# A change to a kernel

A Trainium2 kernel in raw Bass. Each change is traced through the code before it is run; then its result is given, and at the end why.

## The inputs

The reference program's inputs, by name, type and shape:

~~~text
x: float32 [4, 128, 128, 128]
L0_conv_ln0_g: float32 [128]
L0_conv_ln0_b: float32 [128]
L0_conv_ln1_g: float32 [128]
L0_conv_ln1_b: float32 [128]
L0_conv_ln2_g: float32 [128]
L0_conv_ln2_b: float32 [128]
L0_conv_W_out: float32 [128, 128]
L0_conv_W_whiten: float32 [128, 128]
L0_conv_W_key: float32 [512, 128]
L0_conv_W_recep: float32 [128, 128]
L0_conv_W_value: float32 [128, 512]
L0_ffn_gate_w: float32 [64, 128]
L0_ffn_gate_b: float32 [64]
L0_ffn_weight1: float32 [64, 129, 512]
L0_ffn_weight2: float32 [64, 513, 128]
~~~

## The kernel

This version passes the check below. Parts that the changes do not touch are left out, as marked.

~~~python
from contextlib import ExitStack
import concourse.bass as bass
from concourse import mybir
F32 = mybir.dt.float32
F32R = mybir.dt.float32r
U32 = mybir.dt.uint32
ALU = mybir.AluOpType
ACT = mybir.ActivationFunctionType
AX = mybir.AxisListType
P = 128
BATCH, TOKENS = 4, 128 * 128
HALF = 512
UNIT = 2 * HALF
GROUPS = UNIT // P
PAIR_UNITS = TOKENS // HALF
UNITS = BATCH // 2 * PAIR_UNITS
HID = 512
CHUNKS = HID // P
EXPERTS, TOPK, FFN = 64, 8, 512
FC = FFN // P
# ... lines 21 to 27 stand in the diff
for _name, _n in (("g0", P), ("b0", P), ("w_out", P), ("w_whiten", P), ("w_key", HID), ("w_recep", P),
                  ("w_value", HID), ("gate_w", EXPERTS), ("g1", 1), ("b1", 1), ("g2", 1), ("b2", 1),
                  ("gate_b", 1), ("ffn_b1", EXPERTS * FC), ("ffn_b2", EXPERTS)):
    COL[_name] = (_at, _at + _n)
    _at += _n
COLS = _at
# ... lines 34 to 40 stand in the diff
        def sb(name, shape, dt=F32):
            return ctx.enter_context(nc.sbuf_tensor(name, shape, dt))
        def sem(name):
            return ctx.enter_context(nc.semaphore(name))
        C = sb("constants", [P, COLS])
# ... lines 46 to 49 left out
        w_lo = sb("w_key_recep_lo", [P, HID + P], F32R)
        w_gate = sb("w_gate_centred", [P, EXPERTS])
        centre = sb("centre", [P, P])
        bias_kr = sb("bias_key_recep", [P, CHUNKS + 1])
        g_half = sb("minus_half", [P, 2 * TOPK])
# ... lines 55 to 77 stand in the diff
        sm = [sb(f"sums{n}", [P, GROUPS, 2]) for n in range(4)]
        df = [sb(f"diffs{n}", [P, GROUPS]) for n in range(4)]
        va = [sb(f"var{n}", [P, GROUPS]) for n in range(4)]
        neg_mean = [sb(f"neg_mean{n}", [P, GROUPS]) for n in range(2)] + [None, None]
        shift1 = sb("shift1", [P, GROUPS])
        rstd = [sb(f"rstd{n}", [P, GROUPS]) for n in range(4)]
        mx = sb("unit_max8", [P, 2, TOPK])
        mi = sb("unit_index8", [P, 2, TOPK], U32)
        neg = sb("unit_neg_max", [P, 2])
# ... lines 87 to 93 stand in the diff
        v8 = sb("top_values", [P, 2, TOPK])
        pos = sb("top_pos", [P, 2, TOPK], U32)
        posf = sb("top_pos_f", [P, 2, TOPK])
        seq = sb("top_token", [P, 2 * TOPK])
        rows_t = sb("row_parts", [P, 4, 2 * TOPK], U32)
# ... lines 99 to 110 left out
        g_rstd = sb("g_rstd", [P, 2 * TOPK])
        pooled = sb("pooled", [P, 2, 2, P])
        pooled_t = sb("pooled_chan", [P, BATCH, EXPERTS])
        hpre = sb("expert_pre", [P, 2, FC * FG * BATCH])
        hact = sb("expert_hidden", [P, 2, FC * FG * BATCH])
# ... lines 116 to 136 stand in the diff
        fold_mm, fold_raw, fold_bias, fold_ready = sem("fold_mm"), sem("fold_raw"), sem("fold_bias"), sem("fold_ready")
        iota_ready = sem("iota_ready")
        stats_ready = [sem(f"stats_ready{n}") for n in range(4)]
        ln_steps = [sem(f"ln_steps{n}") for n in range(4)]
        z_ready = [sem(f"z_ready{n}") for n in range(4)]
        t0_steps = sem("t0_steps")
        z1_turned, y1_ready, tanh_ready, silu_ready = sem("z1_turned"), sem("y1_ready"), sem("tanh_ready"), sem("silu_ready")
        att_done, t1_ready, res_ready = sem("att_done"), sem("t1_ready"), sem("res_ready")
        z2_turned, y2_ready, y2_lo_ready = sem("z2_turned"), sem("y2_ready"), sem("y2_lo_ready")
        fold_centre, fold_mm2, fold_lo = sem("fold_centre"), sem("fold_mm2"), sem("fold_lo")
        up_copied, up_turned, down_copied = sem("up_copied"), sem("up_turned"), sem("down_copied")
        recep_done, recep_ready = sem("recep_done"), sem("recep_ready")
        key_done, relu_done, value_done = sem("key_done"), sem("relu_done"), sem("value_done")
        sq_done = sem("sq_done")
        rk_ready, rk_turned, x1_ready = sem("rk_ready"), sem("rk_turned"), sem("x1_ready")
        z3_turned, tn_ready = sem("z3_turned"), sem("tn_ready")
        gate_done, lg_ready = sem("gate_done"), sem("lg_ready")
        max_ready, index_ready, neg_ready, exp_ready, cand_kept = (
            sem("max_ready"), sem("index_ready"), sem("neg_ready"), sem("exp_ready"), sem("cand_kept"))
        pick, negm_ready, emax_ready, den_ready = sem("pick"), sem("negm_ready"), sem("emax_ready"), sem("den_ready")
        rows_ready, gathered, probs_ready = sem("rows_ready"), sem("gathered"), sem("probs_ready")
        g_stats_ready, g_ln, pooling, pool_turned = sem("g_stats_ready"), sem("g_ln"), sem("pooling"), sem("pool_turned")
        pooled_ready, up_done, pre_ready, gelu_ready, down_done = (
            sem("pooled_ready"), sem("up_done"), sem("pre_ready"), sem("gelu_ready"), sem("down_done"))
        rowb_ready, row_turned, row_copied = sem("rowb_ready"), sem("row_turned"), sem("row_copied")
        ffnt_ready, ffn_turned, ffno_ready, added_done, final_ready, scattered = (
            sem("ffnt_ready"), sem("ffn_turned"), sem("ffno_ready"), sem("added_done"), sem("final_ready"), sem("scattered"))
# ... lines 164 to 201 stand in the diff
                    wait(sp, x1_ready, b)
# ... lines 203 to 216 stand in the diff
            tt(out=sums, in0=stat[:, :, 1:3], in1=stat[:, :, 4:6], op=ALU.add).then_inc(s, 1)
            tt(out=diff, in0=stat[:, :, 1], in1=stat[:, :, 4], op=ALU.subtract).then_inc(s, 1)
            base(2)
            tt(out=diff, in0=diff, in1=diff, op=ALU.mult).then_inc(s, 1)
            ts(var, sums[:, :, 1], scale / P, eps, ALU.mult, ALU.add).then_inc(s, 1)
            if neg_mu is not None:
                ts(neg_mu, sums[:, :, 0], -0.5, None, ALU.mult).then_inc(s, 1)
                n = 6
            base(3)
            tt(out=diff, in0=diff, in1=quarter, op=ALU.mult).then_inc(s, 1)
            base(n)
            tt(out=var, in0=var, in1=diff, op=ALU.add).then_inc(s, 1)
            base(n + 1)
            tt(out=rs, in0=var, in1=exponent, op=ALU.pow).then_inc(s, 1)
            if shift is not None:
                base(n + 2)
                tt(out=shift, in0=neg_mu, in1=rs, op=ALU.mult).then_inc(s, 1)
        @block.gpsimd
        def _(pool):
            def ln(n, u):
                wait(pool, stats_ready[n], u)
                wait(pool, z_ready[n], at(u, -1))
                ln_on_pool(pool, ln_steps[n], lambda k: wait(pool, ln_steps[n], u, LN_STEPS[n], k),
                           st[n][:, :, :], sm[n][:, :, :], df[n][:, :], va[n][:, :],
# ... lines 241 to 270 stand in the diff
                nc.gpsimd.memset(g_quarter[:, n, :], LN[n][0] / 4).then_inc(pool_const, 1)
            pool.wait_ge(pool_const, 4)
            nc.gpsimd.affine_select(out=ident[:, :], in_=ident[:, :], compare_op=ALU.not_equal, fill=1.0, base=0,
                                    pattern=[[-1, P]], channel_multiplier=1).then_inc(pool_const, 1)
            nc.gpsimd.iota(iota_i[:, 0, :], pattern=[[1, CAND]], base=0, channel_multiplier=0).then_inc(pool_const, 1)
            nc.gpsimd.iota(iota_i[:, 1, :], pattern=[[HALF, PAIR_UNITS], [0, TOPK]], base=0,
# ... lines 277 to 281 left out
            run_steps(pool, step)
            for par in range(2):
                pool.wait_ge(x1_stored[par], 16 * (UNITS // 2))
            for q in range(2):
                pool.wait_ge(rows_ready, q + 1)
                for k in range(TOPK):
                    nc.gpsimd.indirect_dma_start(
                        out=picked[:, q * TOPK + k, :], out_offset=None, in_=out.rearrange("u p (g c) -> (u p g) c", c=P),
                        in_offset=bass.IndirectOffsetOnAxis(ap=rows[:, q * TOPK + k:q * TOPK + k + 1], axis=0)
# ... lines 291 to 294 left out
            for q in range(2):
                pool.wait_ge(final_ready, q + 1)
                for k in range(TOPK):
                    if q or k:
                        pool.wait_ge(scattered, 16 * (q * TOPK + k))
                    nc.gpsimd.indirect_dma_start(
                        out=out.rearrange("u p (g c) -> (u p g) c", c=P),
                        out_offset=bass.IndirectOffsetOnAxis(ap=rows[:, q * TOPK + k:q * TOPK + k + 1], axis=0),
# ... lines 303 to 305 left out
        def _(act):
            def relu(i, ch):
                wait(act, key_done, i, CHUNKS, ch + 1)
                wait(act, value_done, at(i, -1), CHUNKS, ch + 1)
                nc.scalar.activation(hid[:, ch, :], kps[ch % 2][:, :], ACT.Relu,
                                     bias=bias_kr[:, ch:ch + 1]).then_inc(relu_done, 1)
            def square(i, ch):
# ... lines 313 to 345 stand in the diff
                    for g in range(GROUPS):
# ... lines 347 to 369 stand in the diff
            nc.scalar.activation(hid[:, 0, HID:HID + P], kps[0][:, HID:HID + P], ACT.Copy).then_inc(fold_raw, 1)
            nc.scalar.activation(hid[:, 1, 0:HID + P], kps[0][:, 0:HID + P], ACT.Identity,
                                 scale=col("g2")).then_inc(fold_raw, 1)
            nc.scalar.activation(w_out[:, :], col("w_out"), ACT.Copy, scale=0.5).then_inc(fold_ready, 1)
            act.wait_ge(fold_bias, 1)
            nc.scalar.activation(bias_kr[:, 0:CHUNKS], ms[:, 0:CHUNKS], ACT.Copy).then_inc(fold_ready, 1)
            nc.scalar.activation(bias_kr[:, CHUNKS:CHUNKS + 1], ms[:, CHUNKS:CHUNKS + 1], ACT.Copy,
                                 scale=0.5).then_inc(fold_ready, 1)
            act.wait_ge(fold_mm2, 1)
            nc.scalar.activation(w_kr[:, :], kps[1][:, 0:HID + P], ACT.Copy).then_inc(fold_ready, 1)
            nc.scalar.activation(w_hi[:, :], kps[1][:, 0:HID + P], ACT.Copy).then_inc(fold_ready, 1)
            nc.scalar.activation(w_gate[:, :], kv[:, 0:EXPERTS], ACT.Copy).then_inc(fold_ready, 1)
            act.wait_ge(fold_ready, 6)
            run_steps(act, step)
            act.wait_ge(cand_kept, 2 * UNITS)
            act.wait_ge(negm_ready, 1)
            for q in range(2):
                nc.scalar.activation(
                    e_max[:, q, :], cval[:, q * CAND:(q + 1) * CAND].rearrange("p (u k) -> p u k", k=TOPK)[:, :, 0],
                    ACT.Exp, bias=neg_m[:, q:q + 1]).then_inc(emax_ready, 1)
                nc.scalar.activation(prob[:, q, :], v8[:, q, :], ACT.Exp, bias=neg_m[:, q:q + 1]).then_inc(emax_ready, 1)
            for q in range(2):
                act.wait_ge(row_turned, q + 1)
                nc.scalar.activation(row_all[:, q, :], kps[q][:, :], ACT.Copy).then_inc(row_copied, 1)
            def copy_up(g):
# ... lines 395 to 397 left out
                nc.scalar.activation(up_sb[:, g % 2, :], kv[:, HALF * (g % 2):HALF * (g % 2 + 1)],
                                     ACT.Copy).then_inc(up_copied, 1)
            copy_up(0)
            for g in range(LOTS):
                if g + 1 < LOTS:
                    copy_up(g + 1)
                act.wait_ge(pre_ready, g + 1)
                if g >= 2:
                    act.wait_ge(down_done, g - 1)
                nc.scalar.activation(hact[:, g % 2, :], hpre[:, g % 2, :], ACT.Gelu).then_inc(gelu_ready, 1)
        @block.vector
        def _(dve):
            ts, tt, stt = nc.vector.tensor_scalar, nc.vector.tensor_tensor, nc.vector.scalar_tensor_tensor
            def stats(n, src, u):
                for g in range(GROUPS):
                    last = nc.vector.bn_stats(st[n][:, g, :], src[:, g, :])
# ... lines 414 to 483 stand in the diff
            tt(w_lo[:, :], w_kr[:, :], w_hi[:, :].bitcast(F32), ALU.subtract).then_inc(fold_lo, 1)
            run_steps(dve, step)
            count = [0]
            def then(ins):
# ... lines 488 to 490 left out
            dve.wait_ge(cand_kept, 2 * UNITS)
            dve.wait_ge(exp_ready, UNITS)
            dve.wait_ge(iota_ready, 1)
            then(ts(half_bit[:, :], half_bit[:, :], 6, 2, ALU.logical_shift_right, ALU.logical_shift_left))
# ... lines 495 to 498 left out
            ts(neg_m[:, :], v8[:, :, 0], -1.0, None, ALU.mult).then_inc(negm_ready, 1)
            nc.vector.max_index(pos[:, 0, :], v8[:, 0, :], vals[0])
            tt(idxs, idxs, iota_f[:, 1:2, :].to_broadcast([P, 2, CAND]), ALU.add)
            then(nc.vector.max_index(pos[:, 1, :], v8[:, 1, :], vals[1]))
            then(nc.vector.tensor_copy(posf[:, :, :], pos[:, :, :]))
            for q in range(2):
                for k in range(TOPK):
                    last = stt(out=junk2[q][:, k * CAND:(k + 1) * CAND], in0=iota_f[:, 0, :], scalar=posf[:, q, k:k + 1], in1=idxs[:, q, :],
                               op0=ALU.is_equal, op1=ALU.mult, accum_out=seq[:, q * TOPK + k:q * TOPK + k + 1])
# ... lines 508 to 510 left out
            ts(r[:, 1, :], r[:, 0, :], 9, 10, ALU.logical_shift_right, ALU.logical_shift_left)
            ts(r[:, 2, :], r[:, 0, :], P - 1, 3, ALU.bitwise_and, ALU.logical_shift_left)
            then(ts(r[:, 3, :], r[:, 0, :], 7, 3, ALU.logical_shift_right, ALU.bitwise_and))
            tt(r[:, 1, :], r[:, 1, :], r[:, 2, :], ALU.bitwise_or)
            then(tt(r[:, 3, :], r[:, 3, :], half_bit[:, :], ALU.bitwise_or))
            then(tt(r[:, 1, :], r[:, 1, :], r[:, 3, :], ALU.bitwise_or))
            for q in range(2):
                w = slice(q * TOPK, (q + 1) * TOPK)
                ts(rows[:, w], r[:, 1, w], q * 2 * TOKENS, None, ALU.bitwise_or).then_inc(rows_ready, 1)
            dve.wait_ge(rows_ready, 2)
            then(nc.vector.tensor_copy(rowsf[:, :], rows[:, :]))
            for q in range(2):
                dve.wait_ge(emax_ready, 2 * q + 2)
                then(stt(out=junk[:, q * PAIR_UNITS:(q + 1) * PAIR_UNITS], in0=e_max[:, q, :], scalar=1.0,
                         in1=csum[:, q * PAIR_UNITS:(q + 1) * PAIR_UNITS], op0=ALU.mult, op1=ALU.mult,
                         accum_out=den[:, q:q + 1]))
# ... lines 527 to 551 left out
            nc.vector.tensor_copy(pooled_t[:, :, :].rearrange("p b e -> p (b e)"), ms[:, 0:2 * P]).then_inc(pooled_ready, 1)
            def add_share(q, k):
                if k == 0:
                    dve.wait_ge(row_copied, q + 1)
                dst = part if k else share[:, q, :]
# ... lines 557 to 560 left out
            b1 = col("ffn_b1").rearrange("p (g e f) -> p g f e", g=LOTS, e=FG)
            for g in range(LOTS):
# ... lines 563 to 566 left out
                tt(hpre[:, g % 2, :].rearrange("p (f e b) -> p f e b", f=FC, e=FG),
                   kps[0][:, HALF * (g % 2):HALF * (g % 2 + 1)].rearrange("p (f e r) -> p f e r", f=FC, e=FG)[:, :, :, 0:BATCH],
                   b1[:, g, :, :][:, :, :, None].to_broadcast([P, FC, FG, BATCH]), ALU.add).then_inc(pre_ready, 1)
            half = LOTS // 2
            for n, src in enumerate((kps[1], ms)):
                dve.wait_ge(down_done, half * (n + 1))
                nc.vector.tensor_copy(down_sb[:, n * half:(n + 1) * half, :].rearrange("p g c -> p (g c)"),
                                      src[:, :]).then_inc(down_copied, 1)
            dve.wait_ge(ffn_turned, 1)
            for n, src in enumerate((kv, kps[0])):
                for b in range(BATCH):
                    last = tt(ffn_t[:, b, n * half * FG:(n + 1) * half * FG].rearrange("p (g e) -> p g e", e=FG),
                              src[:, :].rearrange("p (g e r) -> p g e r", e=FG, r=32)[:, :, :, b],
                              col("ffn_b2")[:, n * half * FG:(n + 1) * half * FG].rearrange("p (g e) -> p g e", e=FG),
                              ALU.add)
            last.then_inc(ffnt_ready, 1)
            dve.wait_ge(ffn_turned, 2)
            nc.vector.tensor_copy(ffn_o[:, :, :].rearrange("p q c -> p (q c)"), ms[:, 0:2 * P]).then_inc(ffno_ready, 1)
            for q in range(2):
                dve.wait_ge(added_done, q + 1)
                tt(final[:, q * TOPK:(q + 1) * TOPK, :].rearrange("p k c -> p (k c)"),
                   picked[:, q * TOPK:(q + 1) * TOPK, :].rearrange("p k c -> p (k c)"), kps[q][:, :],
                   ALU.add).then_inc(final_ready, 1)
        @block.tensor
        def _(pe):
            mm, turn = nc.tensor.matmul, nc.tensor.transpose
            def turn_all(src, done):
                for g in range(GROUPS):
                    last = turn(ms[:, g * P:(g + 1) * P], src(g), ident[:, :])
                last.then_inc(done, 1)
            def project(dst, i, w, first):
                for n, (wt, y) in enumerate(((w_hi, y2_hi), (w_lo, y2_hi), (w_hi, y2_lo))):
                    if first and n == 2:
                        wait(pe, y2_lo_ready, i)
                    for h in range(2):
                        last = mm(dst[:, h * HALF:(h + 1) * HALF], wt[:, w:w + P],
                                  y[:, i[0] % 2, h * HALF:(h + 1) * HALF], start=(n == 0), stop=(n == 2))
                return last
# ... lines 605 to 679 stand in the diff
            pe.wait_ge(fold_raw, 3)
            for ch in range(CHUNKS + 1):
                last = mm(ms[:, ch:ch + 1], hid[:, 0, ch * P:(ch + 1) * P], col("b2"), start=True, stop=True)
            last.then_inc(fold_bias, 1)
            pe.wait_ge(fold_centre, 1)
            mm(kps[1][:, 0:HID], centre[:, :], hid[:, 1, 0:HID], start=True, stop=True)
            mm(kps[1][:, HID:HID + P], centre[:, :], hid[:, 1, HID:HID + P], start=True, stop=True)
            mm(kv[:, 0:EXPERTS], centre[:, :], col("gate_w"), start=True, stop=True).then_inc(fold_mm2, 1)
            pe.wait_ge(fold_ready, 6)
            pe.wait_ge(fold_lo, 1)
            run_steps(pe, step)
            pe.wait_ge(rowb_ready, 1)
            for q in range(2):
                for k in range(TOPK):
                    last = turn(kps[q][:, k * P:(k + 1) * P], row_b[:, q * TOPK + k, :], ident[:, :])
                last.then_inc(row_turned, 1)
            pe.wait_ge(pooling, 1)
            for q in range(2):
                last = turn(ms[:, q * P:(q + 1) * P], pooled[:, q, 0, :], ident[:, :])
            last.then_inc(pool_turned, 1)
            pe.wait_ge(pooled_ready, 1)
            def up(g):
                pe.wait_ge(lot_loaded[g % RING], 16 * (g // RING + 1))
                if g >= 2:
# ... lines 704 to 710 stand in the diff
                pe.wait_ge(up_copied, g + 1)
                if g >= 2:
                    pe.wait_ge(pre_ready, g - 1)
                else:
                    pe.wait_ge(row_copied, 2)
                for f in range(FC):
                    o = HALF * (g % 2) + f * P
                    last = turn(kps[0][:, o:o + P], up_sb[:, g % 2, f * P:(f + 1) * P], ident[:, :])
                last.then_inc(up_turned, 1)
            def down(g):
                pe.wait_ge(gelu_ready, g + 1)
                dst, o = (kps[1], ms)[g // (LOTS // 2)], g % (LOTS // 2) * P
                for e in range(FG):
                    for f in range(FC):
# ... lines 725 to 731 stand in the diff
                    up(g)
                if 1 <= g <= LOTS:
                    turn_up(g - 1)
                if g >= 2:
                    down(g - 2)
            pe.wait_ge(pre_ready, LOTS)
            for n, dst in enumerate((kv, kps[0])):
                pe.wait_ge(down_copied, n + 1)
                for g in range(LOTS // 2):
                    last = turn(dst[:, g * P:(g + 1) * P], down_sb[:, n * (LOTS // 2) + g, :], ident[:, :])
            last.then_inc(ffn_turned, 1)
            pe.wait_ge(ffnt_ready, 1)
            for q in range(2):
                last = turn(ms[:, q * P:(q + 1) * P],
# ... lines 746 to 748 left out
            for q in range(2):
                for k in range(TOPK):
                    last = mm(kps[q][:, k * P:(k + 1) * P], share[:, q, k * P:(k + 1) * P], ffn_o[:, q, :],
                              start=True, stop=True)
                last.then_inc(added_done, 1)
def kernel(**inputs):
# ... lines 755 to 758 left out
    t = a["x"].reshape(2, 2, P, PAIR_UNITS, HALF // P, P).transpose(0, 3, 5, 1, 4, 2)
    x = np.ascontiguousarray(t).reshape(UNITS, P, GROUPS * P)
    c = np.empty((P, COLS), np.float32)
    parts = {
        "g0": np.broadcast_to(a["L0_conv_ln0_g"], (P, P)), "b0": np.broadcast_to(a["L0_conv_ln0_b"], (P, P)),
        "w_out": a["L0_conv_W_out"].T, "w_whiten": a["L0_conv_W_whiten"], "w_key": a["L0_conv_W_key"].T,
        "w_recep": a["L0_conv_W_recep"].T,
        "w_value": a["L0_conv_W_value"].T.reshape(CHUNKS, P, P).transpose(1, 0, 2).reshape(P, HID),
        "gate_w": a["L0_ffn_gate_w"].T, "g1": a["L0_conv_ln1_g"][:, None], "b1": a["L0_conv_ln1_b"][:, None],
        "g2": a["L0_conv_ln2_g"][:, None], "b2": a["L0_conv_ln2_b"][:, None],
        "gate_b": np.concatenate([a["L0_ffn_gate_b"]] * 2)[:, None],
        "ffn_b1": a["L0_ffn_weight1"][:, P, :].reshape(EXPERTS, FC, P).transpose(2, 0, 1).reshape(P, EXPERTS * FC),
        "ffn_b2": a["L0_ffn_weight2"][:, FFN, :].T,
    }
    for name, value in parts.items():
# ... lines 774 to 776 left out
    wff = np.concatenate([w1, w2.reshape(LOTS, P, FG * FFN)], axis=2)
# ... lines 778 to 785 left out
~~~

## The check

Each version is built for the chip and then run in the instruction-level simulator with its race detector on. The run must end, and the outputs must be finite and agree with the reference within bounds. A version can fail by a data race, a semaphore race, a deadlock, NaN or inf, wrong values, a read of memory that it has not written, or a refusal by the build. The simulator fills memory that was never written with NaN and refuses most reads of bytes that still belong to an earlier tile.

## Change 1, to the kernel above

~~~diff
--- before.py
+++ after.py
@@ -21,7 +21,8 @@
 FG = 4
 LOTS = EXPERTS // FG
 LOT = FG * (FFN + FC * P)
-RING = 3
+RING = 5
+RING_OWN = 3
 CAND = PAIR_UNITS * TOPK
 _at = 0
 COL = {}
@@ -34,7 +35,9 @@
 LN = {0: (1.0 + 1e-5, 1e-11), 1: (1.0, 1e-5), 2: (1.0, 1e-5), 3: (1.0, 1e-5)}
 MEAN = {0: True, 1: True, 2: False, 3: False}
 LN_STEPS = {0: 8, 1: 9, 2: 7, 3: 7}
-FIRST_LOOP, LAST_LOOP = 5, 60
+UNROLL = 4
+AHEAD, BEHIND = 4, 2
+FIRST_LOOP, LAST_LOOP = 5, 56
 def metaformer_kernel(nc, x, cst, wff, out):
     ctx = ExitStack()
     with ctx:
@@ -55,23 +58,22 @@
         g_quarter = sb("quarter_scale", [P, 2, 2 * TOPK])
         def col(name):
             return C[:, COL[name][0]:COL[name][1]]
-        xt = sb("x_tok", [P, 2, GROUPS, P])
-        z0 = sb("z0_tok", [P, GROUPS, P])
+        xt = sb("x_tok", [P, 4, GROUPS, P])
         t0 = sb("t0_tok", [P, 2, GROUPS, P])
         z1 = sb("z1_tok", [P, GROUPS, P])
-        y1 = sb("y1_chan", [P, UNIT])
-        sl = sb("silu_chan", [P, UNIT])
         t1 = sb("t1_tok", [P, GROUPS, P])
         res = sb("residual_tok", [P, 2, GROUPS, P])
-        z2 = sb("z2_tok", [P, GROUPS, P])
         y2_hi = sb("y2_chan_hi", [P, 2, UNIT], F32R)
         y2_lo = sb("y2_chan_lo", [P, 2, UNIT], F32R)
-        gate_r = sb("recep_tanh_chan", [P, UNIT])
         hid = sb("hidden", [P, CHUNKS, UNIT])
-        rk = sb("rkv_chan", [P, UNIT])
         x1 = sb("x1_tok", [P, 2, GROUPS, P])
-        z3 = sb("z3_tok", [P, GROUPS, P])
-        tn = sb("tn_chan", [P, UNIT])
+        work = sb("work", [P, 2 * LOT])
+        def tok(n):
+            return work[:, n * UNIT:(n + 1) * UNIT].rearrange("p (g c) -> p g c", c=P)
+        def chan(n):
+            return work[:, n * UNIT:(n + 1) * UNIT]
+        z0, z2, z3 = tok(0), tok(1), tok(2)
+        y1, sl, gate_r, rk, tn = chan(3), chan(4), chan(5), chan(6), chan(7)
         lg = sb("logits", [P, HALF])
         ex = sb("exp_scratch", [P, HALF])
         st = [sb(f"stats{n}", [P, GROUPS, 6]) for n in range(4)]
@@ -87,7 +89,8 @@
         cval = sb("cand_values", [P, UNITS * TOPK])
         cidx = sb("cand_index", [P, UNITS * TOPK])
         csum = sb("unit_exp_sums", [P, UNITS])
-        ring = sb("expert_weights", [P, RING, LOT])
+        own = sb("expert_weights", [P, RING_OWN, LOT])
+        ring = [own[:, n, :] for n in range(RING_OWN)] + [work[:, n * LOT:(n + 1) * LOT] for n in range(RING - RING_OWN)]
         iota_i = sb("iota_int", [P, 2, CAND], mybir.dt.int32)
         iota_f = sb("iota_pos_tile", [P, 2, CAND])
         half_bit = sb("half_bit", [P, 2 * TOPK], U32)
@@ -116,21 +119,21 @@
         ffn_t = sb("expert_out_chan", [P, BATCH, EXPERTS])
         ffn_o = sb("expert_out", [P, 2, P])
         junk = ex[:, 0:CAND]
-        junk2 = [t.rearrange("p a g c -> p (a g c)") for t in (xt[:, :, :, :], t0[:, :, :, :])]
+        junk2 = [t.rearrange("p a g c -> p (a g c)") for t in (xt[:, 2:4, :, :], t0[:, :, :, :])]
         picked = hid[:, 0:2, :].rearrange("p a (k c) -> p (a k) c", c=P)
         normed = hid[:, 2:4, :].rearrange("p a (k c) -> p (a k) c", c=P)
-        row_b = xt[:, :, :, :].rearrange("p a g c -> p (a g) c")
+        row_b = xt[:, 0:2, :, :].rearrange("p a g c -> p (a g) c")
         row_all = t0[:, :, :, :].rearrange("p a g c -> p a (g c)")
         share = res[:, :, :, :].rearrange("p a g c -> p a (g c)")
         part = t1[:, :, :].rearrange("p g c -> p (g c)")
         up_sb = z1[:, :, :].rearrange("p (a g) c -> p a (g c)", a=2)
-        down_sb = xt[:, :, :, :].rearrange("p a g c -> p (a g) c")
+        down_sb = xt[:, 2:4, :, :].rearrange("p a g c -> p (a g) c")
         final = x1[:, :, :, :].rearrange("p a g c -> p (a g) c")
         kps = [ctx.enter_context(nc.psum_tensor(f"key{n}", [P, UNIT], F32)) for n in range(2)]
         kv = ctx.enter_context(nc.psum_tensor("kv", [P, UNIT], F32))
         ms = ctx.enter_context(nc.psum_tensor("misc", [P, UNIT], F32))
         cst_loaded = sem("cst_loaded")
-        x_loaded = [sem("x_loaded0"), sem("x_loaded1")]
+        x_loaded = [sem(f"x_loaded{n}") for n in range(4)]
         x1_stored = [sem("x1_stored0"), sem("x1_stored1")]
         lot_loaded = [sem(f"lot_loaded{n}") for n in range(RING)]
         pool_const = sem("pool_const")
@@ -164,38 +167,38 @@
         def at(u, d):
             return (u[0] + d, u[1])
         def num(u):
-            return u[0] if u[1] is None else u[1] * 2 + u[0]
+            return u[0] if u[1] is None else u[1] * UNROLL + u[0]
         def real(u):
             return u[1] is not None or 0 <= u[0] < UNITS
         def wait(eng, s, u, per=1, k=None):
             v = per * u[0] + (per if k is None else k)
             if u[1] is not None:
-                eng.wait_ge(s, u[1] * (2 * per) + v)
+                eng.wait_ge(s, u[1] * (UNROLL * per) + v)
             elif v > 0:
                 eng.wait_ge(s, v)
-        def wait_dma(eng, s, u):
-            v = 16 * (u[0] // 2 + 1)
+        def wait_dma(eng, s, u, n):
+            v = 16 * (u[0] // n + 1)
             if u[1] is not None:
-                eng.wait_ge(s, u[1] * 16 + v)
+                eng.wait_ge(s, u[1] * (16 * UNROLL // n) + v)
             elif v > 0:
                 eng.wait_ge(s, v)
         def run_steps(eng, step):
-            for i in range(-3, FIRST_LOOP):
+            for i in range(-AHEAD, FIRST_LOOP):
                 step((i, None))
-            with eng.Fori(0, (LAST_LOOP - FIRST_LOOP + 1) // 2) as j:
-                step((FIRST_LOOP, j))
-                step((FIRST_LOOP + 1, j))
-            for i in range(LAST_LOOP + 1, UNITS + 2):
+            with eng.Fori(0, (LAST_LOOP - FIRST_LOOP + 1) // UNROLL) as j:
+                for n in range(UNROLL):
+                    step((FIRST_LOOP + n, j))
+            for i in range(LAST_LOOP + 1, UNITS + BEHIND):
                 step((i, None))
         block = ctx.enter_context(nc.Block())
         @block.sync
         def _(sp):
             def load_x(u):
                 if real(u):
-                    wait(sp, res_ready, at(u, -2))
-                    sp.dma_start(xt[:, u[0] % 2, :, :].rearrange("p g c -> p (g c)"),
+                    wait(sp, res_ready, at(u, -4))
+                    sp.dma_start(xt[:, u[0] % 4, :, :].rearrange("p g c -> p (g c)"),
                                  x[bass.ds(num(u), 1), :, :].rearrange("a p n -> (a p) n")
-                                 ).then_inc(x_loaded[u[0] % 2], 16)
+                                 ).then_inc(x_loaded[u[0] % 4], 16)
             def step(i):
                 b = at(i, -1)
                 if real(b):
@@ -203,14 +206,17 @@
                     sp.dma_start(out[bass.ds(num(b), 1), :, :].rearrange("a p n -> (a p) n"),
                                  x1[:, b[0] % 2, :, :].rearrange("p g c -> p (g c)")
                                  ).then_inc(x1_stored[b[0] % 2], 16)
-                load_x(at(i, 3))
+                load_x(at(i, 5))
             sp.dma_start(C[:, :], cst[:, :]).then_inc(cst_loaded, 16)
-            for n in range(RING):
-                sp.dma_start(ring[:, n, :], wff[n, :, :]).then_inc(lot_loaded[n], 16)
+            load_x((0, None))
+            for n in range(RING_OWN):
+                sp.dma_start(ring[n], wff[n, :, :]).then_inc(lot_loaded[n], 16)
             run_steps(sp, step)
-            for g in range(RING, LOTS):
-                sp.wait_ge(down_done, g - RING + 1)
-                sp.dma_start(ring[:, g % RING, :], wff[g, :, :]).then_inc(lot_loaded[g % RING], 16)
+            sp.wait_ge(index_ready, UNITS)
+            for g in range(RING_OWN, LOTS):
+                if g >= RING:
+                    sp.wait_ge(down_done, g - RING + 1)
+                sp.dma_start(ring[g % RING], wff[g, :, :]).then_inc(lot_loaded[g % RING], 16)
         def ln_on_pool(pool, s, base, stat, sums, diff, var, neg_mu, shift, rs, exponent, quarter, scale, eps):
             tt, ts = nc.gpsimd.tensor_tensor, nc.gpsimd.tensor_scalar
             n = 5
@@ -241,30 +247,29 @@
                            neg_mean[n][:, :] if MEAN[n] else None, shift1[:, :] if n == 1 else None, rstd[n][:, :],
                            g_half[:, 0:GROUPS], g_quarter[:, min(n, 1), 0:GROUPS], *LN[n])
             def step(i):
-                d, a, f, b, c = at(i, 3), at(i, 2), at(i, 1), at(i, -1), at(i, -2)
+                d, a, e, b, c = at(i, 4), at(i, 3), at(i, 1), at(i, -1), at(i, -2)
+                if real(e):
+                    ln(2, e)
                 if real(a):
                     wait(pool, z_ready[0], a)
                     wait(pool, t1_ready, at(a, -2))
-                    nc.gpsimd.tensor_tensor(out=z0[:, :, :], in0=z0[:, :, :],
-                                            in1=col("g0")[:, None, :].to_broadcast([P, GROUPS, P]),
+                    nc.gpsimd.tensor_tensor(out=z0, in0=z0, in1=col("g0")[:, None, :].to_broadcast([P, GROUPS, P]),
                                             op=ALU.mult).then_inc(t0_steps, 1)
                     wait(pool, t0_steps, a, 2, 1)
-                    nc.gpsimd.tensor_tensor(out=t0[:, a[0] % 2, :, :], in0=z0[:, :, :],
+                    nc.gpsimd.tensor_tensor(out=t0[:, a[0] % 2, :, :], in0=z0,
                                             in1=col("b0")[:, None, :].to_broadcast([P, GROUPS, P]),
                                             op=ALU.add).then_inc(t0_steps, 1)
+                if real(b):
+                    ln(3, b)
+                if real(a):
+                    ln(1, a)
+                if real(d):
+                    ln(0, d)
                 if real(c):
                     wait(pool, index_ready, c)
                     v = num(c) * TOPK
                     nc.gpsimd.tensor_copy(cval[:, bass.ds(v, TOPK)], mx[:, c[0] % 2, :]).then_inc(cand_kept, 1)
                     nc.gpsimd.tensor_copy(cidx[:, bass.ds(v, TOPK)], mi[:, c[0] % 2, :]).then_inc(cand_kept, 1)
-                if real(a):
-                    ln(1, a)
-                if real(b):
-                    ln(3, b)
-                if real(f):
-                    ln(2, f)
-                if real(d):
-                    ln(0, d)
             nc.gpsimd.memset(ident[:, :], 0.0).then_inc(pool_const, 1)
             nc.gpsimd.memset(g_half[:, :], -0.5).then_inc(pool_const, 1)
             for n in range(2):
@@ -313,33 +318,47 @@
                 wait(act, relu_done, i, CHUNKS, ch + 1)
                 nc.scalar.activation(hid[:, ch, :], hid[:, ch, :], ACT.Square).then_inc(sq_done, 1)
             def step(i):
-                a, f, b, c = at(i, 2), at(i, 1), at(i, -1), at(i, -2)
+                a, f, e, c = at(i, 3), at(i, 2), at(i, 1), at(i, -2)
                 if real(i):
                     relu(i, 0)
+                if real(c):
+                    wait(act, z3_turned, c)
+                    wait(act, gate_done, at(c, -1))
+                    nc.scalar.activation(tn, ms[:, :], ACT.Copy).then_inc(tn_ready, 1)
+                if real(i):
+                    square(i, 0)
+                    relu(i, 1)
+                    square(i, 1)
+                if real(e):
+                    wait(act, z2_turned, e)
+                    wait(act, recep_done, at(e, -2))
+                    wait(act, key_done, at(e, -2), CHUNKS)
+                    nc.scalar.activation(y2_hi[:, e[0] % 2, :], ms[:, :], ACT.Copy).then_inc(y2_ready, 1)
+                if real(i):
+                    relu(i, 2)
+                    square(i, 2)
                 if real(f):
                     wait(act, z1_turned, f)
                     wait(act, silu_ready, at(f, -1))
-                    nc.scalar.activation(y1[:, :], ms[:, :], ACT.Identity, bias=col("b1"),
+                    nc.scalar.activation(y1, ms[:, :], ACT.Identity, bias=col("b1"),
                                          scale=col("g1")).then_inc(y1_ready, 1)
                     wait(act, y1_ready, f)
                     wait(act, att_done, at(f, -1))
-                    nc.scalar.activation(sl[:, :], y1[:, :], ACT.Tanh, scale=0.5).then_inc(tanh_ready, 1)
-                if real(i):
-                    square(i, 0)
-                    relu(i, 1)
+                    nc.scalar.activation(sl, y1, ACT.Tanh, scale=0.5).then_inc(tanh_ready, 1)
+                if real(i):
+                    relu(i, 3)
+                if real(c):
+                    wait(act, gate_done, c)
+                    wait(act, index_ready, at(c, -1))
+                    wait(act, exp_ready, at(c, -1))
+                    nc.scalar.activation(lg[:, :], ms[:, 0:HALF], ACT.Identity,
+                                         bias=col("gate_b")).then_inc(lg_ready, 1)
+                if real(i):
+                    square(i, 3)
                     wait(act, recep_done, i)
                     wait(act, rk_ready, at(i, -1))
-                    nc.scalar.activation(gate_r[:, :], ms[:, :], ACT.Tanh, bias=bias_kr[:, CHUNKS:CHUNKS + 1],
+                    nc.scalar.activation(gate_r, ms[:, :], ACT.Tanh, bias=bias_kr[:, CHUNKS:CHUNKS + 1],
                                          scale=0.5).then_inc(recep_ready, 1)
-                    square(i, 1)
-                if real(c):
-                    wait(act, neg_ready, c)
-                    wait(act, exp_ready, at(c, -1))
-                    nc.scalar.activation(ex[:, :], lg[:, :], ACT.Exp, bias=neg[:, c[0] % 2:c[0] % 2 + 1],
-                                         accum_out=csum[:, bass.ds(num(c), 1)]).then_inc(exp_ready, 1)
-                if real(i):
-                    relu(i, 2)
-                    square(i, 2)
                 if real(a):
                     wait(act, z1_turned, at(a, -1))
                     wait(act, ln_steps[1], a, LN_STEPS[1])
@@ -347,23 +366,10 @@
                         last = nc.scalar.activation(z1[:, g, :], t0[:, a[0] % 2, g, :], ACT.Identity,
                                                     bias=shift1[:, g:g + 1], scale=rstd[1][:, g:g + 1])
                     last.then_inc(z_ready[1], 1)
-                if real(i):
-                    relu(i, 3)
-                    square(i, 3)
-                if real(b):
-                    wait(act, z3_turned, b)
-                    wait(act, gate_done, at(b, -1))
-                    nc.scalar.activation(tn[:, :], ms[:, :], ACT.Copy).then_inc(tn_ready, 1)
-                if real(f):
-                    wait(act, z2_turned, f)
-                    wait(act, key_done, at(f, -2), CHUNKS)
-                    nc.scalar.activation(y2_hi[:, f[0] % 2, :], ms[:, :], ACT.Copy).then_inc(y2_ready, 1)
-                if real(b):
-                    wait(act, gate_done, b)
-                    wait(act, index_ready, at(b, -1))
-                    wait(act, exp_ready, at(b, -1))
-                    nc.scalar.activation(lg[:, :], ms[:, 0:HALF], ACT.Identity,
-                                         bias=col("gate_b")).then_inc(lg_ready, 1)
+                if real(c):
+                    wait(act, neg_ready, c)
+                    nc.scalar.activation(ex[:, :], lg[:, :], ACT.Exp, bias=neg[:, c[0] % 2:c[0] % 2 + 1],
+                                         accum_out=csum[:, bass.ds(num(c), 1)]).then_inc(exp_ready, 1)
             act.wait_ge(cst_loaded, 16)
             act.wait_ge(fold_mm, 1)
             nc.scalar.activation(hid[:, 0, 0:HID], kps[0][:, 0:HID], ACT.Copy).then_inc(fold_raw, 1)
@@ -414,70 +420,70 @@
                 last.then_inc(stats_ready[n], 1)
             def scale_rows(n, dst, src, u):
                 wait(dve, ln_steps[n], u, LN_STEPS[n])
-                tt(dst[:, :, :], src[:, :, :], rstd[n][:, :, None].to_broadcast([P, GROUPS, P]),
+                tt(dst, src, rstd[n][:, :, None].to_broadcast([P, GROUPS, P]),
                    ALU.mult).then_inc(z_ready[n], 1)
             def flat(t):
                 return t.rearrange("p g c -> p (g c)")
             def step(i):
-                d, a, f, b, c = at(i, 3), at(i, 2), at(i, 1), at(i, -1), at(i, -2)
+                d, a, f, e, b, c = at(i, 4), at(i, 3), at(i, 2), at(i, 1), at(i, -1), at(i, -2)
+                if real(b):
+                    wait(dve, value_done, b, CHUNKS)
+                    wait(dve, recep_ready, b)
+                    wait(dve, rk_turned, at(b, -1))
+                    stt(out=rk, in0=gate_r, scalar=1.0, in1=kv[:, :], op0=ALU.add,
+                        op1=ALU.mult).then_inc(rk_ready, 1)
                 if real(a):
                     wait(dve, ln_steps[0], a, LN_STEPS[0])
                     wait(dve, t0_steps, at(a, -1), 2)
                     for g in range(GROUPS):
-                        last = ts(z0[:, g, :], xt[:, a[0] % 2, g, :], neg_mean[0][:, g:g + 1],
+                        last = ts(z0[:, g, :], xt[:, a[0] % 4, g, :], neg_mean[0][:, g:g + 1],
                                   rstd[0][:, g:g + 1], ALU.add, ALU.mult)
                     last.then_inc(z_ready[0], 1)
+                if real(e):
+                    wait(dve, z2_turned, at(e, -1))
+                    scale_rows(2, z2, t1[:, :, :], e)
+                if real(b):
+                    wait(dve, rk_turned, b)
+                    wait_dma(dve, x1_stored[b[0] % 2], at(b, -2), 2)
+                    tt(flat(x1[:, b[0] % 2, :, :]), flat(res[:, b[0] % 2, :, :]), ms[:, :],
+                       ALU.add).then_inc(x1_ready, 1)
+                    wait(dve, x1_ready, b)
+                    stats(3, x1[:, b[0] % 2, :, :], b)
+                if real(e):
+                    wait(dve, y2_ready, e)
+                    wait(dve, recep_done, at(e, -2))
+                    tt(y2_lo[:, e[0] % 2, :], ms[:, :], y2_hi[:, e[0] % 2, :].bitcast(F32),
+                       ALU.subtract).then_inc(y2_lo_ready, 1)
+                if real(a):
+                    wait(dve, t0_steps, a, 2)
+                    stats(1, t0[:, a[0] % 2, :, :], a)
+                if real(e):
+                    stt(out=flat(res[:, e[0] % 2, :, :]), in0=flat(t1[:, :, :]), scalar=2.0,
+                        in1=flat(xt[:, e[0] % 4, :, :]), op0=ALU.mult, op1=ALU.add).then_inc(res_ready, 1)
+                if real(b):
+                    wait(dve, z3_turned, at(b, -1))
+                    scale_rows(3, z3, x1[:, b[0] % 2, :, :], b)
+                if real(f):
+                    wait(dve, tanh_ready, f)
+                    stt(out=sl, in0=sl, scalar=1.0, in1=y1, op0=ALU.add, op1=ALU.mult).then_inc(silu_ready, 1)
                 if real(c):
                     wait(dve, cand_kept, at(c, -2), 2)
                     wait(dve, exp_ready, at(c, -2))
                     wait(dve, lg_ready, c)
-                if real(b):
-                    wait(dve, value_done, b, CHUNKS)
-                    wait(dve, recep_ready, b)
-                    wait(dve, rk_turned, at(b, -1))
-                    stt(out=rk[:, :], in0=gate_r[:, :], scalar=1.0, in1=kv[:, :], op0=ALU.add,
-                        op1=ALU.mult).then_inc(rk_ready, 1)
+                if real(d):
+                    wait_dma(dve, x_loaded[d[0] % 4], d, 4)
+                    stats(0, xt[:, d[0] % 4, :, :], d)
                 if real(c):
                     nc.vector.max(mx[:, c[0] % 2, :], lg[:, :]).then_inc(max_ready, 1)
                     wait(dve, max_ready, c)
                     ts(neg[:, c[0] % 2:c[0] % 2 + 1], mx[:, c[0] % 2, 0:1], -1.0, None, ALU.mult).then_inc(neg_ready, 1)
                     nc.vector.max_index(mi[:, c[0] % 2, :], mx[:, c[0] % 2, :], lg[:, :]).then_inc(index_ready, 1)
                 if real(f):
-                    wait(dve, tanh_ready, f)
-                    stt(out=sl[:, :], in0=sl[:, :], scalar=1.0, in1=y1[:, :], op0=ALU.add,
-                        op1=ALU.mult).then_inc(silu_ready, 1)
-                if real(a):
-                    wait(dve, t0_steps, a, 2)
-                    stats(1, t0[:, a[0] % 2, :, :], a)
-                if real(b):
-                    wait(dve, rk_turned, b)
-                    wait_dma(dve, x1_stored[b[0] % 2], at(b, -2))
-                    tt(flat(x1[:, b[0] % 2, :, :]), flat(res[:, b[0] % 2, :, :]), ms[:, :],
-                       ALU.add).then_inc(x1_ready, 1)
-                    wait(dve, x1_ready, b)
-                    stats(3, x1[:, b[0] % 2, :, :], b)
-                if real(f):
                     wait(dve, att_done, f)
                     wait(dve, res_ready, at(f, -1))
                     tt(flat(t1[:, :, :]), flat(t0[:, f[0] % 2, :, :]), ms[:, :], ALU.add).then_inc(t1_ready, 1)
                     wait(dve, t1_ready, f)
                     stats(2, t1, f)
-                    stt(out=flat(res[:, f[0] % 2, :, :]), in0=flat(t1[:, :, :]), scalar=2.0,
-                        in1=flat(xt[:, f[0] % 2, :, :]), op0=ALU.mult, op1=ALU.add).then_inc(res_ready, 1)
-                if real(b):
-                    wait(dve, z3_turned, at(b, -1))
-                    scale_rows(3, z3, x1[:, b[0] % 2, :, :], b)
-                if real(f):
-                    wait(dve, z2_turned, at(f, -1))
-                    scale_rows(2, z2, t1, f)
-                if real(d):
-                    wait_dma(dve, x_loaded[d[0] % 2], d)
-                    stats(0, xt[:, d[0] % 2, :, :], d)
-                if real(f):
-                    wait(dve, y2_ready, f)
-                    wait(dve, key_done, at(f, -2), CHUNKS)
-                    tt(y2_lo[:, f[0] % 2, :], ms[:, :], y2_hi[:, f[0] % 2, :].bitcast(F32),
-                       ALU.subtract).then_inc(y2_lo_ready, 1)
             dve.wait_ge(pool_const, 5)
             ts(centre[:, :], ident[:, :], -1.0 / P, None, ALU.add).then_inc(fold_centre, 1)
             dve.wait_ge(fold_ready, 5)
@@ -605,75 +611,85 @@
             def key(i, ch):
                 wait(pe, relu_done, i, CHUNKS, ch - 1)
                 project(kps[ch % 2], i, ch * P, ch == 0).then_inc(key_done, 1)
-            def value(i, ch):
+            def value(i, ch, halves=(0, 1)):
                 wait(pe, sq_done, i, CHUNKS, ch + 1)
                 if ch == 0:
                     wait(pe, rk_ready, at(i, -1))
-                for h in range(2):
+                for h in halves:
                     last = mm(kv[:, h * HALF:(h + 1) * HALF], col("w_value")[:, ch * P:(ch + 1) * P],
                               hid[:, ch, h * HALF:(h + 1) * HALF], start=(ch == 0), stop=(ch == CHUNKS - 1))
-                last.then_inc(value_done, 1)
+                if halves[-1] == 1:
+                    last.then_inc(value_done, 1)
             def step(i):
-                f, b = at(i, 1), at(i, -1)
-                m, fr, bk = real(i), real(f), real(b)
-                if m:
+                f, e, b, c = at(i, 2), at(i, 1), at(i, -1), at(i, -2)
+                if real(i):
                     wait(pe, y2_ready, i)
                     key(i, 0)
-                if fr:
+                if real(c):
+                    wait(pe, z_ready[3], c)
+                    if real(at(f, -1)):
+                        wait(pe, t1_ready, at(f, -1))
+                    else:
+                        wait(pe, recep_ready, (min(i[0] - 1, UNITS - 1), i[1]))
+                    turn_all(lambda g: z3[:, g, :], z3_turned)
+                if real(i):
+                    key(i, 1)
+                if real(b):
+                    wait(pe, rk_ready, b)
+                    if real(c):
+                        wait(pe, tn_ready, c)
+                    else:
+                        wait(pe, t1_ready, at(f, -1))
+                    turn_all(lambda g: rk[:, g * P:(g + 1) * P], rk_turned)
+                if real(i):
+                    value(i, 0)
+                if real(e):
+                    wait(pe, z_ready[2], e)
+                    if real(b):
+                        wait(pe, x1_ready, b)
+                    else:
+                        wait(pe, t1_ready, at(f, -1))
+                    turn_all(lambda g: z2[:, g, :], z2_turned)
+                if real(i):
+                    key(i, 2)
+                    value(i, 1)
+                if real(f):
                     wait(pe, z_ready[1], f)
-                    wait(pe, lg_ready, at(i, -2))
+                    if real(e):
+                        wait(pe, y2_lo_ready, e)
                     turn_all(lambda g: z1[:, g, :], z1_turned)
-                if m:
-                    key(i, 1)
-                    if fr:
+                if real(i):
+                    key(i, 3)
+                if real(c):
+                    wait(pe, tn_ready, c)
+                    if real(f):
                         wait(pe, y1_ready, f)
+                    elif real(e):
+                        wait(pe, y2_lo_ready, e)
+                    elif real(b):
+                        wait(pe, x1_ready, b)
+                    for h in range(2):
+                        last = mm(ms[h * EXPERTS:(h + 1) * EXPERTS, 0:HALF], w_gate[:, :],
+                                  tn[:, h * HALF:(h + 1) * HALF], start=True, stop=True)
+                    last.then_inc(gate_done, 1)
+                if real(i):
+                    value(i, 2, (0,))
+                    if real(c):
+                        wait(pe, lg_ready, c)
                     else:
-                        wait(pe, lg_ready, at(i, -2))
+                        wait(pe, y1_ready, f)
                     project(ms, i, HID, False).then_inc(recep_done, 1)
-                    value(i, 0)
-                if bk:
-                    wait(pe, rk_ready, b)
-                    if m:
-                        wait(pe, recep_ready, i)
-                    else:
-                        wait(pe, lg_ready, at(i, -2))
-                    turn_all(lambda g: rk[:, g * P:(g + 1) * P], rk_turned)
-                if m:
-                    key(i, 2)
-                if fr:
+                    value(i, 2, (1,))
+                if real(f):
                     wait(pe, silu_ready, f)
-                    if bk:
-                        wait(pe, x1_ready, b)
-                    elif m:
+                    if real(i):
                         wait(pe, recep_ready, i)
                     for g in range(GROUPS):
                         last = mm(ms[:, g * P:(g + 1) * P], sl[:, g * P:(g + 1) * P], w_out[:, :],
                                   start=True, stop=True)
                     last.then_inc(att_done, 1)
-                if m:
-                    value(i, 1)
-                    key(i, 3)
-                    value(i, 2)
-                if bk:
-                    wait(pe, z_ready[3], b)
-                    if fr:
-                        wait(pe, t1_ready, f)
-                    turn_all(lambda g: z3[:, g, :], z3_turned)
-                if m:
+                if real(i):
                     value(i, 3)
-                if fr:
-                    wait(pe, z_ready[2], f)
-                    if bk:
-                        wait(pe, tn_ready, b)
-                    turn_all(lambda g: z2[:, g, :], z2_turned)
-                if bk:
-                    wait(pe, tn_ready, b)
-                    if fr:
-                        wait(pe, y2_lo_ready, f)
-                    for h in range(2):
-                        last = mm(ms[h * EXPERTS:(h + 1) * EXPERTS, 0:HALF], w_gate[:, :],
-                                  tn[:, h * HALF:(h + 1) * HALF], start=True, stop=True)
-                    last.then_inc(gate_done, 1)
             pe.wait_ge(cst_loaded, 16)
             mm(kps[0][:, 0:HID], col("w_whiten"), col("w_key"), start=True, stop=True)
             mm(kps[0][:, HID:HID + P], col("w_whiten"), col("w_recep"), start=True, stop=True).then_inc(fold_mm, 1)
@@ -704,7 +720,7 @@
                     pe.wait_ge(up_copied, g - 1)
                 for e in range(FG):
                     last = mm(kv[32 * e:32 * e + BATCH, HALF * (g % 2):HALF * (g % 2 + 1)],
-                              pooled_t[:, :, g * FG + e], ring[:, g % RING, e * FFN:(e + 1) * FFN],
+                              pooled_t[:, :, g * FG + e], ring[g % RING][:, e * FFN:(e + 1) * FFN],
                               start=True, stop=True)
                 last.then_inc(up_done, 1)
             def turn_up(g):
@@ -725,7 +741,7 @@
                         w = FG * FFN + (e * FC + f) * P
                         last = mm(dst[32 * e:32 * e + BATCH, o:o + P],
                                   hact[:, g % 2, (f * FG + e) * BATCH:(f * FG + e + 1) * BATCH],
-                                  ring[:, g % RING, w:w + P], start=(f == 0), stop=(f == FC - 1))
+                                  ring[g % RING][:, w:w + P], start=(f == 0), stop=(f == FC - 1))
                 last.then_inc(down_done, 1)
             for g in range(LOTS + 2):
                 if g < LOTS:
~~~

### Trace

1. Hunks in order.
 - Constants: RING 3 to 5, RING_OWN 3, UNROLL 4, AHEAD 4, BEHIND 2, LAST_LOOP 56.
 - Buffers: `xt` grows to four slots. `z0, z2, z3, y1, sl, gate_r, rk, tn` become slices of `work`. `ring` becomes a list, slots 3 and 4 lying in `work`.
 - Aliases: `junk2`, `row_b` and `down_sb` take halves of `xt`. `x_loaded` has four semaphores.
 - Helpers: `num`, `wait`, `wait_dma` and `run_steps` are generalised.
 - Sync: loads run five units ahead; the tail loads lots 3 and 4 after `index_ready`.
 - Pool, ACT, DVE, PE: the step order and unit offsets change, so the sharing of PSUM `ms` changes too.
 - Expert matmuls index `ring[g % RING]`.

2. Loop arithmetic. The range 5..56 is 52 units, 13 trips of 4. For j=0, n=0 the unit is 5; for j=12, n=3 it is 8+48=56. The furthest unit named in the loop is the load 56+5=61, below 64. Slots mod 4 and mod 2 survive an offset of 4j. `wait_dma` with n=4 adds 16 per trip and with n=2 adds 32: one and two transfers per semaphore per trip. The counts agree.

3. Space. LOT = 4*(512+512) = 4096 floats, so `work` has 8192 floats, exactly eight slices of 1024. The eight removed buffers held the same 32 KiB. Own ring slots stay three. The growth is 8 KiB in `xt`; the printed buffers add up to roughly 197 KiB, and some allocations are left out, so the exact total cannot be formed. Nothing printed reaches the roughly 208 KiB limit.

4. Can a load overwrite live `xt`? Unit u waits `res_ready, at(u, -4)`. The readers of unit u-4 are stats 0, z0 and the residual `stt`, the residual last on DVE, and it raises `res_ready`. At step -4 unit 1 is loaded; unit 0 comes from `load_x((0, None))`. Stats 0 at step i reads unit i+4, loaded at step i-1.

5. Do lots 3 and 4 enter `work` too early? `sp.wait_ge(index_ready, UNITS)` needs unit 63's logits, hence `gate_done` (tn read), `z3_turned`, and `rk_turned` through x1(63). z0, z2, y1, sl and gate_r of unit 63 were used up further back in that chain. Lot 5 waits `down_done` >= 1 for slot 0. Lot 3 is first read after `lot_loaded[3]` >= 16. Closed.

6. DVE buffers. x1(b) reads `res[b % 2]` before res(e) writes that slot, as e=b+2, with `wait(dve, x1_ready, b)` between them. `t1` is rewritten only after `wait(dve, res_ready, at(f, -1))`, which is res(e). z2(e) reads t1 after `ln_steps[2]`. For y2, `recep_done, at(e, -2)` guards both halves, and recep follows key 3 in the PE order.

7. ACT exp lost its `exp_ready, at(c, -1)` wait. Does `ex` have an unordered rewrite? In the same step the `lg` activation waits on exactly that value earlier on ACT. Closed there.

8. Pool. ln(1,a) follows t0(a); its `st[1]` reads are completed through `base(...)` waits before the next t0, and DVE stats 1 waits that t0. st[0], st[2] and st[3] are rewritten after DVE waits on the matching `ln_steps`.

9. Deadlock, middle step i=20. PE: key0(20), z3(18), key1, rk(19), value0, z2(21), key2, value1, z1(22), key3, gate(18), value2 half 0, recep(20), value2 half 1, att(22), value3. ACT: tn(18) between relu0 and square0, y2(21) after square1, y1(22) after square2, lg(18) after relu3, then gate_r(20). DVE: rk(19), z0(23), z2(21), x1(19), y2_lo(21), z3(19), silu(22), max(18), t1(22). Each wait names something earlier in this order or from an earlier step, so no cycle appears.

10. `ms` ownership in the same middle step.
 - z3(18) waits t1_ready(21), the reader of att.
 - rk waits tn_ready(18), z2 waits x1_ready(19), z1 waits y2_lo_ready(21).
 - gate waits y1_ready(22), and recep waits `lg_ready, c`.
 - att waits recep_ready(20).
 Every writer waits for the reader of the contents before it.

11. First trips. i=-2: z1(0) and att(0) behind silu(0). i=-1: z2(0) waits t1_ready(0). i=0: recep waits y1_ready(2). i=1: rk(0) waits t1_ready(2). i=2: z3(0) waits t1_ready(3). All are guarded.

12. Last trips on PE.
 - i=62: z3(60) waits t1_ready(63); z2(63), gate(60) behind y2_lo_ready(63), recep(62) behind lg_ready(60). No att, as f=64.
 - i=63: z3(61) waits recep_ready(62), gate(61) waits x1_ready(62), recep(63) waits lg_ready(61).
 - i=64: z3(62) waits recep_ready(63). rk(63) waits tn_ready(62). Gate(62) waits tn_ready(62) and x1_ready(63), then writes `ms[..., 0:HALF]`. `real(i)` is false, so the block holding `wait(pe, lg_ready, c)` is skipped. f is not real, so no att follows.
 - i=65: c=63, f-1=66. The branch is `wait(pe, recep_ready, (min(i[0] - 1, UNITS - 1), i[1]))`, value 64, for unit 63, met long before. Then `turn_all` writes z3(63) into all of `ms`.

13. Does anything else put the read of gate(62) before that turn? The reader is ACT's `nc.scalar.activation(lg[:, :], ms[:, 0:HALF], ACT.Identity, ...)` for unit 62, which raises lg_ready to 63. The other wait of the turn is z_ready[3] of unit 63. DVE issues that at its step 64 under `if real(b)`, after z3_turned(62), x1_ready(63) and ln_steps[3] of 63. DVE's `wait(dve, lg_ready, c)` for unit 62 stands later in that step. Pool's ln(3,63) precedes its `index_ready` wait for 62. recep_ready(63) was raised at ACT step 63, before lg(62). No chain reaches lg(62).

14. So PE's transposes of z3(63) and ACT's read of gate(62) touch bank 0 of `ms` unordered, on all partitions. The Trainium skill's PSUM page says two engines on one bank and quadrant at once raise a collision and must be guarded by semaphore. Even without a simultaneous access, a late ACT read would take transposed z3 values as logits.

15. Remaining tail. The final gate(63) waits tn_ready(63) and x1_ready(63), and tn(63) reads ms before it. The expert code's `ring[g % RING][:, ...]` is an ordinary slice. `row_b` uses `xt` slots 0 and 1, `junk2` and `down_sb` slots 2 and 3, and no load is pending then.

16. Weighing. Counts, space and liveness hold. The one fault is at PE step 65: the turn of z3 for unit 63 is guarded by recep_ready alone, while `ms` holds gate(62). The missing edge is there on every schedule, so the race detector should report it before any value comparison. Forecast: a data race on PSUM `ms`.

Verdict before the run: it fails with a data race (chance of passing: 6 in 100).

### Result

The version failed with a data race.

~~~text
PsumBankConflict: PSUM bank conflict (core 0): PE WRITE(misc) and the earlier Activation READ(misc) both use PSUM bank 6, partitions 0-31, and nothing orders them: the earlier instruction is Activation instruction #1477 and engine PE is only synchronized with Activation instructions through #1476.
Prior Instruction I-2482 : ACT Activation wait:S[exp_ready]>=62 out=[dt.float32@logits_set:[[512, 128], [1, 512]]] in=[dt.float32@misc_set:[[1024, 128], [1, 512]], dt.float32@constants_set+1732:[[2053, 128], [1, 1]], 1, 0] func=ActivationFunctionType.Identity  update:S[lg_ready]++1
Current Instruction I-5889 :  PE Matmult wait:S[recep_ready]>=64 out=[dt.float32@misc_set:[[1024, 128], [1, 128]]] in=[dt.float32@ident_set:[[128, 128], [1, 128]], dt.float32@work_set+2048:[[8192, 128], [1, 128]]] start_tensor_calc=True stop_tensor_calc=True is_transpose=True tile_size=(128, 128) tile_position=(0, 0) 
~~~

## Trying a fix

Steps 12 to 14 found it: the PE transpose of `z3` behind `recep_ready` >= 64 is step 65's turn for unit 63, and Activation #1477 is unit 62's `lg` read of `misc`. The `else` branch needs `lg_ready` of the preceding unit, here 63.

~~~diff
--- before.py
+++ after.py
@@ -632,4 +632,5 @@
                     else:
                         wait(pe, recep_ready, (min(i[0] - 1, UNITS - 1), i[1]))
+                        wait(pe, lg_ready, at(c, -1))
                     turn_all(lambda g: z3[:, g, :], z3_turned)
                 if real(i):
~~~

The branch runs only at steps 63, 64 and 65 and now asks `lg_ready` for 61, 62 and 63. The first two are already met; the third orders the turn behind ACT's read of unit 62. That read needs gate(62), issued by PE at step 64, and no part of z3(63)'s turn, so no cycle forms. No space or increment count changes. The tail beyond step 65 has not been run, so a hidden fault there is the remaining risk. Chance of passing: 88 in 100.

The patched version passed the check.

The run confirms that waiting for `lg_ready` of the preceding unit closes the fault, and no second one showed in the tail; it was not run on a chip. The patch cures it. The numbers 61, 62 and 63 given for `lg_ready` above are the counts waited for; they stand for the logit reads of units 60, 61 and 62. The `recep_ready` wait left beside it adds no order at step 65. The change gives up no part.

## Why change 1 failed

The rule is that a turn into `ms` must follow the last reader of what `ms` holds. It comes from the Trainium skill's PSUM page, which makes simultaneous access to one bank and quadrant by two engines an error; a chip is exposed too, and a late ACT read would take wrong logits.

Before the change, the rk turn of step 64 waited `lg_ready, at(i, -2)`, ahead of z3(63).

The trace in hindsight. Steps 12 to 14 decided it: the tail was followed by hand to i=65, the wait was found already met, and the chains through DVE, Pool and ACT were tested and found not to reach lg(62). Step 15 is false in one detail: at i=65 b is 64 and not real, so the final gate(63) waits `tn_ready` alone; `x1_ready` for unit 63 was waited for by gate(62) one step earlier, so nothing is left open by it. Step 3's sum is somewhat high: the printed allocations come to about 192 KiB, not 197, with others left out; the program reached the simulator, so the build did accept it. The patched version keeps the rest of the schedule and passes, which supports steps 4 to 11 as far as the simulator goes.

To carry over. When a reordered software pipeline shares one PSUM tensor and picks its guard by which units are real, run every drain step by hand and check that each writer's fallback wait names the reader of the contents written last, including contents written in the previous step.
